# Transformer block: single-head attention and SiLU-gated feed-forward, both layer-normed

A Trainium2 kernel in Tile, and a series of changes to it. Each change is traced through the code, then its result is given.

The kernel handles 2048 tokens as four groups of 512, in three phases: projections to Q, K and V, softmax attention with output projection, and the gated feed-forward. TensorE multiplies operands that `split` stores as a high and a low half, three matmuls per product in `mm3`, into eight PSUM banks. Scores of 16 key blocks per group go through a ring of 24 `st` buffers, where `soft_step` subtracts the maximum, exponentiates and splits them ahead of `attend`. Large constant tiles such as `a1`, `a2`, `f4` and `f2` are renamed from phase to phase, and stacked pools are released so that later ones take their space. Tile dependencies, traced in code order, supply all the waits between engines and DMAs.

## The reference

~~~python
import numpy as np
import jax
import jax.numpy as jnp
def _softmax(x, axis=-1):
    return jax.nn.softmax(x, axis=axis)
def _gelu(x):
    return jax.nn.gelu(x, approximate=True)
def _silu(x):
    return jax.nn.silu(x)
def _sigmoid(x):
    return jax.nn.sigmoid(x)
def _layernorm(x, axis=-1, eps=1e-05):
    m = jnp.mean(x, axis=axis, keepdims=True)
    v = jnp.var(x, axis=axis, keepdims=True)
    return (x - m) / jnp.sqrt(v + eps)
def _scatter_add(tgt, idx, src, axis=0):
    return tgt.at[idx].add(src)
def _segment_sum(src, seg, n):
    return jax.ops.segment_sum(src, seg, n)
kernel_name = 'mk_sandwich_d1_jaxref_r4_050e3d'
def setup_inputs(seed: int=0):
    np.random.seed(seed)
    _w = jnp.asarray
    def _L0_attn_setup():
        import jax, jax.numpy as jnp
        import numpy as np
        H = 1024
        D = H // 4
        key = jax.random.key(seed)
        k1, k2, k3, k4, k5 = jax.random.split(key, 5)
        x = jax.random.normal(k1, (4, 1024, H), dtype=jnp.float32)
        s_in = 1.0 / np.sqrt(H)
        Wqkv = jax.random.normal(k2, (H, 3 * D), dtype=jnp.float32) * s_in
        bqkv = jax.random.normal(k3, (3 * D,), dtype=jnp.float32) * 0.01
        Wo = jax.random.normal(k4, (D, H), dtype=jnp.float32) * (1.0 / np.sqrt(D))
        bo = jax.random.normal(k5, (H,), dtype=jnp.float32) * 0.01
        return {'x': x, 'Wqkv': Wqkv, 'bqkv': bqkv, 'Wo': Wo, 'bo': bo}
    _L0_attn_in = _L0_attn_setup()
    def _L0_ffn_setup():
        import jax, jax.numpy as jnp
        import numpy as np
        D = 1024
        F = 2752
        B, S = (4, 512)
        key = jax.random.key(seed)
        k_x, k_g, k_u, k_d = jax.random.split(key, 4)
        scale = 0.02
        return {'x': jax.random.normal(k_x, (B, S, D), dtype=jnp.float32), 'W_gate': jax.random.normal(k_g, (F, D), dtype=jnp.float32) * scale, 'W_up': jax.random.normal(k_u, (F, D), dtype=jnp.float32) * scale, 'W_down': jax.random.normal(k_d, (D, F), dtype=jnp.float32) * scale}
    _L0_ffn_in = _L0_ffn_setup()
    _d = {'L0_attn_x': _L0_attn_in['x'], 'L0_attn_Wqkv': _L0_attn_in['Wqkv'], 'L0_attn_bqkv': _L0_attn_in['bqkv'], 'L0_attn_Wo': _L0_attn_in['Wo'], 'L0_attn_bo': _L0_attn_in['bo'], 'L0_ffn_W_gate': _L0_ffn_in['W_gate'], 'L0_ffn_W_up': _L0_ffn_in['W_up'], 'L0_ffn_W_down': _L0_ffn_in['W_down']}
    _x0 = _d['L0_attn_x']
    _d['L0_attn_x'] = jax.random.normal(jax.random.fold_in(jax.random.key(seed), 1), (1, 2048, 1024), dtype=_x0.dtype)
    del _x0
    return _d
def reference(L0_attn_x, L0_attn_Wqkv, L0_attn_bqkv, L0_attn_Wo, L0_attn_bo, L0_ffn_W_gate, L0_ffn_W_up, L0_ffn_W_down):
    def _L0_attn_ref(x, Wqkv, bqkv, Wo, bo):
        import jax, jax.numpy as jnp
        import numpy as np
        H = 1024
        D = H // 4
        B, S, C = x.shape
        d = C // 4
        qkv = jnp.einsum('bsc,cf->bsf', x, Wqkv) + bqkv
        qkv = qkv.reshape(B, S, 3, d)
        q, k, v = (qkv[:, :, 0], qkv[:, :, 1], qkv[:, :, 2])
        scale = 1.0 / jnp.sqrt(jnp.float32(d)).astype(x.dtype)
        attn = jnp.einsum('bqd,bkd->bqk', q, k) * scale
        attn = jax.nn.softmax(attn, axis=-1)
        out = jnp.einsum('bqk,bkd->bqd', attn, v)
        return jnp.einsum('bqd,dc->bqc', out, Wo) + bo
    def _L0_ffn_ref(x, W_gate, W_up, W_down):
        import jax, jax.numpy as jnp
        import numpy as np
        D = 1024
        F = 2752
        B, S = (4, 512)
        out_shape = x.shape[:-1] + (W_down.shape[0],)
        xt = x.reshape(-1, x.shape[-1])
        up = xt @ W_up.T
        gate = jax.nn.silu(xt @ W_gate.T)
        y = gate * up @ W_down.T
        return y.reshape(out_shape)
    x = L0_attn_x
    x = x + _layernorm(_L0_attn_ref(_layernorm(x, axis=-1), L0_attn_Wqkv, L0_attn_bqkv, L0_attn_Wo, L0_attn_bo), axis=-1)
    x = x + _layernorm(_L0_ffn_ref(_layernorm(x, axis=-1), L0_ffn_W_gate, L0_ffn_W_up, L0_ffn_W_down), axis=-1)
    return x
_drawn_inputs = setup_inputs
def setup_inputs(seed=0):
    import zlib
    import numpy as np
    out = dict(_drawn_inputs(seed))
    spreads = {}
    factors = {}
    for name, (base, spread) in spreads.items():
        noise = np.random.default_rng([zlib.crc32(name.encode()), seed]).standard_normal(out[name].shape)
        drawn = base * np.exp(spread * noise) if base else spread * noise
        out[name] = jnp.asarray(drawn.astype(out[name].dtype))
    for name, factor in factors.items():
        out[name] = (out[name] * factor).astype(out[name].dtype)
    return out
~~~

## The kernel

This version passes the check below.

~~~python
from contextlib import ExitStack
import concourse.bass as bass
import concourse.tile as tile
from concourse import mybir
from concourse.masks import make_identity
from concourse._compat import with_exitstack
F32 = mybir.dt.float32
F32R = mybir.dt.float32r
AF = mybir.ActivationFunctionType
ALU = mybir.AluOpType
AX = mybir.AxisListType
PSUM = bass.MemoryType.PSUM
P = 128
T = 2048
C = 1024
D = 256
F = 2752
NT = T // P
NC_ = C // P
G = 512
NG = T // G
TB = G // P
FB = F // P
FR = F - FB * P
NKB = T // P
EPS = 1e-5
@with_exitstack
def block_kernel(ctx, tc, x, wqk, wv, bqk, bv, wo, bo, wgu, wlast, wd, out):
    nc = tc.nc
    def pool(name, side=None, **kw):
        return tc.alloc_tile_pool(name=name, bufs=1, side=side, reuse_waits="tile", **kw)
    def tl(p, shape, dt, name):
        return p.tile(shape, dt, tag=name, name=name, bufs=1)
    cpool = pool("const")
    ident = tl(cpool, [P, P], F32, "ident")
    make_identity(nc, ident)
    bqk_s = tl(cpool, [P, 4], F32, "bqk_s")
    bv_s = tl(cpool, [P, D], F32, "bv_s")
    bo_s = tl(cpool, [P, C], F32, "bo_s")
    mhalf = tl(cpool, [P, 1], F32, "mhalf")
    nc.vector.memset(mhalf, -0.5)
    ones = tl(cpool, [P, 2], F32, "ones")
    nc.vector.memset(ones, 1.0)
    NSM = 10
    small = [tl(cpool, [P, 32], F32, f"small{i}") for i in range(NSM)]
    small_n = [0]
    def small_tile():
        small_n[0] += 1
        return small[small_n[0] % NSM]
    bank_pool = pool("banks", space=PSUM)
    bank = [tl(bank_pool, [P, 512], F32, f"bank{i}") for i in range(8)]
    dram = ctx.enter_context(tc.tile_pool(name="dram", bufs=1, space=bass.MemoryType.DRAM))
    q_d = [tl(dram, [P, 2, G], F32, f"q_d{g}") for g in range(NG)]
    x1_d = [tl(dram, [P, C], F32, f"x1_d{t}") for t in range(NT)]
    a1 = tl(cpool, [P, 8, 2, 512], F32R, "a1")
    a2 = tl(cpool, [P, 8, 2, 512], F32R, "a2")
    f4 = [tl(cpool, [P, C], F32, f"f4_{i}") for i in range(5)]
    f2 = [tl(cpool, [P, 512], F32, f"f2_{i}") for i in range(5)]
    rpool = pool("right", side="right")
    kx = tl(rpool, [P, 8, 2, 512], F32R, "kx")
    wvo = tl(rpool, [P, 4, 2, 512], F32R, "wvo")
    qa = tl(rpool, [P, 2, 2, 512], F32R, "qa")
    def slot(t, i):
        return t[:, i, :, :]
    def f32(ap):
        return ap.bitcast(F32)
    def split(hi, lo, src, lo_engine=None):
        nc.scalar.copy(hi, src)
        (lo_engine or nc.vector).tensor_tensor(lo, src, f32(hi), ALU.subtract)
    def norm_stats(halves):
        s = small_tile()
        for i, h in enumerate(halves):
            nc.vector.bn_stats(s[:, 6 * i : 6 * i + 6], h)
        return norm_finish(s)
    def norm_finish(s):
        nc.vector.bn_aggr(s[:, 12:14], s[:, 0:12])
        nc.gpsimd.tensor_scalar(s[:, 14:15], s[:, 13:14], EPS, None, ALU.add)
        nc.gpsimd.tensor_tensor(s[:, 15:16], s[:, 14:15], mhalf, ALU.pow)
        return s[:, 12:13], s[:, 15:16], s
    def norm_rows(t):
        m, r, _ = norm_stats([t[:, 0:512], t[:, 512:1024]])
        nc.vector.tensor_scalar(t, t, m, r, ALU.subtract, ALU.mult)
    def transpose_rows(t, dst, tb, banks):
        for hf in range(2):
            b = banks[hf]
            for j in range(4):
                cb = 4 * hf + j
                nc.tensor.transpose(b[:, j * P : (j + 1) * P], t[:, cb * P : (cb + 1) * P], ident)
            src = b.rearrange("p (j t) -> p j t", j=4)
            cols = slice(tb * P, (tb + 1) * P)
            split(dst[:, 4 * hf : 4 * hf + 4, 0, cols], dst[:, 4 * hf : 4 * hf + 4, 1, cols], src)
    def mm3(o, w, m, first, last):
        nc.tensor.matmul(o, w[0], m[0], start=first, stop=False)
        nc.tensor.matmul(o, w[0], m[1], start=False, stop=False)
        nc.tensor.matmul(o, w[1], m[0], start=False, stop=last)
    def kT(d, g):
        return slot(kx, 4 * d + g)
    vt = a1.rearrange("p a b c -> p (a b c)").rearrange("p (k h d) -> p k h d", h=2, d=D)
    xin, wraw, qst = f4[0:3], f4[3:5], f2[0:2]
    vst = [f2[4][:, 0:D], f2[4][:, D:]]
    wv_s = wvo.rearrange("p a b c -> p (a b c)").rearrange("p (k h d) -> p k h d", h=2, d=D)
    wqk_pool = pool("wqk", side="right")
    wqk_s = [tl(wqk_pool, [P, 8, 2, P], F32R, f"wqk{i}") for i in range(4)]
    x0_pool = pool("x0")
    xT = [tl(x0_pool, [P, 8, 2, G], F32R, "xT0"), a2]
    def load_x(t):
        nc.sync.dma_start(xin[t % 3], x[t * P : (t + 1) * P, :])
    raw_n = [0]
    def load_wqk(i):
        r = wraw[raw_n[0] % 2].rearrange("p (c f) -> p c f", f=P)
        raw_n[0] += 1
        nc.scalar.dma_start(r, wqk[i])
        split(wqk_s[i][:, :, 0, :], wqk_s[i][:, :, 1, :], r)
    def load_wv(i):
        r = wraw[raw_n[0] % 2].rearrange("p (c f) -> p c f", f=D)
        raw_n[0] += 1
        nc.scalar.dma_start(r, wv[:, 4 * i : 4 * i + 4, :])
        split(wv_s[:, 4 * i : 4 * i + 4, 0, :], wv_s[:, 4 * i : 4 * i + 4, 1, :], r)
    def prep1(t, banks):
        norm_rows(xin[t % 3])
        transpose_rows(xin[t % 3], xT[(t // TB) % 2], t % TB, banks)
        if t + 3 < NT:
            load_x(t + 3)
    def qk(g, i, b):
        xg = xT[g % 2]
        for c in range(8):
            mm3(b, (wqk_s[i][:, c, 0, :], wqk_s[i][:, c, 1, :]), (xg[:, c, 0, :], xg[:, c, 1, :]), c == 0, c == 7)
        if i < 2 or g == 0:
            dst = kT(i, g) if i < 2 else qa[:, i - 2, :, :]
            nc.scalar.activation(dst[:, 0, :], b, AF.Identity, bias=bqk_s[:, i : i + 1])
            nc.vector.scalar_tensor_tensor(dst[:, 1, :], b, bqk_s[:, i : i + 1], f32(dst[:, 0, :]), ALU.add, ALU.subtract)
        else:
            s = qst[i % 2]
            nc.scalar.activation(s, b, AF.Identity, bias=bqk_s[:, i : i + 1])
            nc.sync.dma_start(q_d[g][:, i - 2, :], s)
    def v_block(g, tb, b):
        xg = xT[g % 2]
        cols = slice(tb * P, (tb + 1) * P)
        for c in range(8):
            nc.tensor.matmul(b, xg[:, c, 0, cols], wv_s[:, c, :, :].rearrange("p a f -> p (a f)"), start=(c == 0), stop=False)
            nc.tensor.matmul(b[:, D:], xg[:, c, 1, cols], wv_s[:, c, 0, :], start=False, stop=(c == 7))
        k = g * TB + tb
        s = vst[tb % 2]
        nc.vector.tensor_tensor(s, b[:, :D], bv_s, ALU.add)
        nc.vector.tensor_tensor(s, b[:, D:], s, ALU.add)
        split(vt[:, k, 0, :], vt[:, k, 1, :], s)
    load_x(0)
    load_wv(0)
    load_x(1)
    load_wv(1)
    load_x(2)
    nc.scalar.dma_start(bv_s, bv.partition_broadcast(P))
    nc.scalar.dma_start(bqk_s, bqk)
    for tb in range(TB):
        prep1(tb, (bank[2 * (tb % 2)], bank[2 * (tb % 2) + 1]))
        load_wqk(tb)
        v_block(0, tb, bank[6 + tb % 2])
    nc.scalar.dma_start(bo_s, bo.partition_broadcast(P))
    NS = 24
    NPS = 8
    LAG = 2
    qraw = f4[4].rearrange("p (d q) -> p d q", d=2)
    qs, st, ps = [qa, None], [None] * NS, [None] * NPS
    mx, acc = f2[0:2], f2[3:5]
    oT = a2[:, 0:2, :, :]
    xr, at = f4[0:2], f4[2:4]
    wo_s = wvo.rearrange("p a b c -> p (a b c)").rearrange("p (d h c) -> p d h c", d=2, h=2)
    def stile(g, kb):
        return st[(16 * g + kb + 8) % NS]
    def pslot(g, kb):
        return ps[(16 * g + kb) % NPS]
    def q_load(g):
        nc.sync.dma_start(qraw, q_d[g])
        q = qs[g % 2]
        nc.gpsimd.tensor_copy(q[:, :, 0, :], qraw)
        nc.gpsimd.tensor_tensor(q[:, :, 1, :], qraw, f32(q[:, :, 0, :]), ALU.subtract)
    def scores(g, kb):
        b = bank[kb % 4]
        q = qs[g % 2]
        cols = slice((kb % 4) * P, (kb % 4 + 1) * P)
        for d in range(2):
            k = kT(d, kb // 4)
            mm3(b, (k[:, 0, cols], k[:, 1, cols]), (q[:, d, 0, :], q[:, d, 1, :]), d == 0, d == 1)
        nc.scalar.copy(stile(g, kb), b)
        if kb == 1:
            nc.vector.tensor_tensor(mx[g % 2], b, stile(g, 0), ALU.max)
        elif kb > 1:
            nc.vector.tensor_tensor(mx[g % 2], b, mx[g % 2], ALU.max)
    def max_rows(g, b):
        for j in range(4):
            nc.tensor.transpose(b[:, j * P : (j + 1) * P], mx[g % 2][:, j * P : (j + 1) * P], ident)
        s = small_tile()
        nc.vector.tensor_reduce(s[:, 0:4], b.rearrange("p (j k) -> p j k", j=4), AX.X, ALU.max)
        nc.vector.tensor_copy(mx[g % 2].rearrange("p (j k) -> p j k", j=4), s[:, 0:4].unsqueeze(2).to_broadcast([P, 4, P]))
    def max_cols(g, b):
        for j in range(4):
            nc.tensor.transpose(b[:, j * P : (j + 1) * P], mx[g % 2][:, j * P : (j + 1) * P], ident)
        nc.scalar.copy(mx[g % 2], b)
    def shift_exp(n):
        g, kb = divmod(n, NKB)
        s = stile(g, kb)
        tc.keep_in_program_order(nc.vector.tensor_tensor(s, s, mx[g % 2], ALU.subtract))
        nc.scalar.activation(s, s, AF.Exp, scale=1.0 / 16.0)
    def split_p(n):
        g, kb = divmod(n, NKB)
        s, p = stile(g, kb), pslot(g, kb)
        split(p[:, 0, :], p[:, 1, :], s)
        if kb == 1:
            nc.gpsimd.tensor_tensor(acc[g % 2], s, stile(g, 0), ALU.add)
        elif kb > 1:
            nc.gpsimd.tensor_tensor(acc[g % 2], s, acc[g % 2], ALU.add)
    soft_n = [0, 0]
    def soft_step(limit):
        if soft_n[0] < min(limit + LAG, NG * NKB):
            shift_exp(soft_n[0])
            soft_n[0] += 1
        if soft_n[1] < limit and soft_n[1] <= soft_n[0] - LAG or soft_n[0] == NG * NKB and soft_n[1] < limit:
            split_p(soft_n[1])
            soft_n[1] += 1
    def attend(g, kb):
        p = pslot(g, kb)
        for d in range(2):
            cols = slice(d * P, (d + 1) * P)
            mm3(bank[4 + d], (vt[:, kb, 0, cols], vt[:, kb, 1, cols]), (p[:, 0, :], p[:, 1, :]), kb == 0, kb == NKB - 1)
    def attend_out():
        for d in range(2):
            split(oT[:, d, 0, :], oT[:, d, 1, :], bank[4 + d])
    def proj(g):
        b = bank[4]
        for tb in range(TB):
            nc.tensor.matmul(b[:, 2 * tb : 2 * tb + 2], acc[g % 2][:, tb * P : (tb + 1) * P], ones, start=True, stop=True)
        rs = small_tile()
        nc.vector.reciprocal(rs[:, 0:8], b[:, 0:8])
        for tb in range(TB):
            i = g * TB + tb
            xt, a = xr[tb % 2], at[tb % 2]
            nc.sync.dma_start(xt, x[i * P : (i + 1) * P, :])
            for h in range(2):
                b = bank[(6, 0, 2, 6)[tb] + h]
                cols = slice(h * 512, h * 512 + 512)
                tok = slice(tb * P, (tb + 1) * P)
                for d in range(2):
                    mm3(b, (oT[:, d, 0, tok], oT[:, d, 1, tok]), (wo_s[:, d, 0, cols], wo_s[:, d, 1, cols]), d == 0, d == 1)
                nc.vector.scalar_tensor_tensor(a[:, cols], b, rs[:, 2 * tb : 2 * tb + 1], bo_s[:, cols], ALU.mult, ALU.add)
            m, r, s = norm_stats([a[:, 0:512], a[:, 512:1024]])
            nc.gpsimd.tensor_scalar(s[:, 16:17], m, r, -1.0, ALU.mult, ALU.mult)
            nc.scalar.activation(a, a, AF.Identity, bias=s[:, 16:17], scale=r)
            nc.gpsimd.tensor_tensor(xt, xt, a, ALU.add)
            nc.sync.dma_start(x1_d[i], xt)
    for g in range(NG):
        for i in range(4):
            qk(g, i, bank[4 + i % 2])
            if g + 1 < NG:
                prep1((g + 1) * TB + i, (bank[2 * (i % 2)], bank[2 * (i % 2) + 1]))
        if 0 < g < NG - 1:
            for tb in range(TB):
                v_block(g, tb, bank[6 + tb % 2])
    x0_pool.release()
    wqk_pool.release()
    spool = pool("s")
    qp_pool = pool("qp", side="right")
    qb = tl(qp_pool, [P, 2, 2, 512], F32R, "qb")
    p01 = tl(qp_pool, [P, 2, 2, 512], F32R, "p01")
    xi = [tl(qp_pool, [P, C], F32, f"xi{i}") for i in range(4)]
    for i in range(NS):
        st[i] = xi[i // 2][:, (i % 2) * 512 : (i % 2) * 512 + 512] if i < 8 else tl(spool, [P, 512], F32, f"st{i}")
    qs[1] = qb
    for i in range(NPS):
        ps[i] = slot(p01, i) if i < 2 else slot(a2, i)
    for kb in range(NKB):
        scores(0, kb)
    q_load(1)
    for tb in range(TB):
        v_block(NG - 1, tb, bank[6 + tb % 2])
        if tb == 1:
            max_rows(0, bank[4])
        if tb == 3:
            max_cols(0, bank[5])
    for d in range(2):
        nc.scalar.dma_start(xr[d], wo[d * P : (d + 1) * P, :])
        split(wo_s[:, d, 0, :], wo_s[:, d, 1, :], xr[d])
    def load_x1(t):
        nc.sync.dma_start(xi[t % 4], x1_d[t])
    def prep3(t, banks):
        xt = xi[t % 4]
        norm_rows(xt)
        transpose_rows(xt, kx, t % TB, banks)
    for g in range(NG):
        if g + 1 < NG:
            for kb in range(NKB):
                scores(g + 1, kb)
                if kb >= 4:
                    soft_step(g * NKB + NPS)
            if g + 2 < NG:
                q_load(g + 2)
        if g > 0:
            proj(g - 1)
        for kb in range(NKB):
            attend(g, kb)
            if g + 1 < NG and kb == 3:
                max_rows(g + 1, bank[6])
            if g + 1 < NG and kb == 5:
                max_cols(g + 1, bank[7])
            soft_step(g * NKB + kb + 1 + NPS)
            if g == NG - 2 and kb == 8:
                for tb in range(TB):
                    load_x1(tb)
            if g == NG - 1 and kb % 3 == 2 and kb < 12:
                tb = kb // 3
                prep3(tb, (bank[2 * (tb % 2)], bank[2 * (tb % 2) + 1]))
        attend_out()
    spool.release()
    spool = pool("p3")
    NW = 4
    NR = 2
    wt = [tl(spool, [P, 8, 2, P], F32R, f"wt{i}") for i in range(2)]
    wt += [t.rearrange("p a b c -> p (a b c)").rearrange("p (c h f) -> p c h f", h=2, f=P) for t in (qb, p01)]
    ht20 = tl(spool, [P, 2, 512], F32R, "ht20")
    ht21 = tl(spool, [P, 2, 512], F32R, "ht21")
    wdt = [tl(spool, [P, 2, 512], F32R, "wdt0"), slot(qa, 0), slot(qa, 1)]
    wr = [f4[4]] + [tl(spool, [P, C], F32, f"wr{i}") for i in range(1, NR)]
    wdr = f2[3:5]
    hs = f2[0:3]
    xo = xr
    y0 = [at[i // 2][:, (i % 2) * 512 : (i % 2) * 512 + 512] for i in range(4)]
    ht = [slot(a1, i) for i in range(8)] + [slot(a2, i) for i in range(8)] + [slot(wvo, i) for i in range(4)] + [ht20, ht21]
    w_n, wd_n = [0], [0]
    def load_w(src):
        i = w_n[0]
        w_n[0] += 1
        r, w = wr[i % NR].rearrange("p (c f) -> p c f", f=P), wt[i % NW]
        nc.sync.dma_start(r, src)
        split(w[:, :, 0, :], w[:, :, 1, :], r)
        return w
    def load_wd(fb, half, w=None):
        i = wd_n[0]
        wd_n[0] += 1
        r = wdr[i % 2]
        if w is None:
            w = wdt[i % 3]
        n = P if fb < FB else FR
        nc.sync.dma_start(r[:n, :], wd[fb * P : fb * P + n, half * 512 : half * 512 + 512])
        if fb < FB:
            split(w[:, 0, :], w[:, 1, :], r)
        else:
            split(w[0:FR, 0, :], w[FR : 2 * FR, 0, :], r[:FR, :])
        return w
    gu = {}
    gu[0] = (load_w(wgu[0, 0]), load_w(wgu[0, 1]))
    proj(NG - 1)
    xT3 = kx
    nc.vector.memset(f32(ht[FB]), 0.0)
    def gemm_gu(w, b):
        for c in range(8):
            mm3(b, (w[:, c, 0, :], w[:, c, 1, :]), (xT3[:, c, 0, :], xT3[:, c, 1, :]), c == 0, c == 7)
    h_n = [0]
    def gate_up(fb, mm, step):
        s = hs[h_n[0] % 3]
        h_n[0] += 1
        h = ht[fb]
        if fb < FB:
            bg, bu = mm[(2 * step) % 4], mm[(2 * step + 1) % 4]
            gemm_gu(gu[fb][0], bg)
            gemm_gu(gu[fb][1], bu)
            nc.scalar.activation(s, bg, AF.Silu)
            nc.vector.tensor_tensor(s, bu, s, ALU.mult)
            split(h[:, 0, :], h[:, 1, :], s)
        else:
            b = mm[(2 * step) % 4]
            gemm_gu(gu[fb][0], b)
            nc.scalar.activation(s[:FR, :], b[:FR, :], AF.Silu)
            nc.vector.tensor_tensor(s[:FR, :], b[FR : 2 * FR, :], s[:FR, :], ALU.mult)
            nc.scalar.copy(h[:FR, 0, :], s[:FR, :])
            nc.vector.tensor_copy(h[FR : 2 * FR, 0, :], s[:FR, :])
            nc.vector.tensor_tensor(h[:FR, 1, :], s[:FR, :], f32(h[:FR, 0, :]), ALU.subtract)
    def down(fb, w, acc):
        h = ht[fb]
        for tb in range(TB):
            cols = slice(tb * P, (tb + 1) * P)
            if fb < FB:
                mm3(acc[tb], (h[:, 0, cols], h[:, 1, cols]), (w[:, 0, :], w[:, 1, :]), fb == 0, False)
            else:
                nc.tensor.matmul(acc[tb], h[:, 0, cols], w[:, 0, :], start=False, stop=False)
                nc.tensor.matmul(acc[tb], h[:, 1, cols], w[:, 0, :], start=False, stop=True)
    for g in range(NG):
        mm = bank[0:4] if g % 2 == 0 else bank[4:8]
        acc = bank[4:8] if g % 2 == 0 else bank[0:4]
        for fb in range(FB + 1):
            if fb not in gu:
                gu[fb] = (load_w(wgu[fb, 0]), load_w(wgu[fb, 1])) if fb < FB else (load_w(wlast),)
            gate_up(fb, mm, fb)
            if fb > 0:
                down(fb - 1, load_wd(fb - 1, 0), acc)
        gu = {}
        down(FB, load_wd(FB, 0), acc)
        for tb in range(TB):
            nc.vector.tensor_copy(y0[tb], acc[tb])
        if g + 1 < NG:
            for tb in range(TB):
                load_x1((g + 1) * TB + tb)
        for fb in range(FB + 1):
            down(fb, load_wd(fb, 1), mm)
            if g + 1 < NG and fb >= 4 and fb % 4 == 0 and fb // 4 <= TB:
                tb = fb // 4 - 1
                prep3((g + 1) * TB + tb, (acc[2 * (tb % 2)], acc[2 * (tb % 2) + 1]))
        if g + 1 < NG:
            gu[0] = (load_w(wgu[0, 0]), load_w(wgu[0, 1]))
        for tb in range(TB):
            t = g * TB + tb
            xt = xo[t % 2]
            nc.sync.dma_start(xt, x1_d[t])
            m, r, s = norm_stats([y0[tb], mm[tb]])
            nc.gpsimd.tensor_scalar(s[:, 16:17], m, r, -1.0, ALU.mult, ALU.mult)
            z = hs[h_n[0] % 3]
            h_n[0] += 1
            nc.scalar.activation(z, mm[tb], AF.Identity, bias=s[:, 16:17], scale=r)
            nc.vector.tensor_scalar(y0[tb], y0[tb], m, r, ALU.subtract, ALU.mult)
            nc.vector.tensor_tensor(xt[:, 512:], xt[:, 512:], z, ALU.add)
            nc.gpsimd.tensor_tensor(xt[:, :512], xt[:, :512], y0[tb], ALU.add)
            nc.sync.dma_start(out[t * P : (t + 1) * P, :], xt)
    spool.release()
    qp_pool.release()
    rpool.release()
    bank_pool.release()
    cpool.release()
def kernel(L0_attn_x, L0_attn_Wqkv, L0_attn_bqkv, L0_attn_Wo, L0_attn_bo, L0_ffn_W_gate, L0_ffn_W_up, L0_ffn_W_down):
    import numpy as np
    import concourse.bacc as bacc
    from concourse.bass_utils import run_bass_kernel_spmd
    def blocks(w):
        return w.reshape(NC_, P, -1, P).transpose(2, 1, 0, 3)
    x, w, b = np.asarray(L0_attn_x), np.asarray(L0_attn_Wqkv), np.asarray(L0_attn_bqkv)
    wgt, wut = np.asarray(L0_ffn_W_gate).T, np.asarray(L0_ffn_W_up).T
    arrays = {
        "x": x.reshape(T, C),
        "wqk": blocks(np.concatenate([w[:, D : 2 * D], w[:, :D]], axis=1)),
        "wv": w[:, 2 * D :].reshape(NC_, P, D).transpose(1, 0, 2),
        "bqk": np.concatenate([b[D : 2 * D], b[:D]]).reshape(4, P).T,
        "bv": b[2 * D :],
        "wo": np.asarray(L0_attn_Wo),
        "bo": np.asarray(L0_attn_bo),
        "wgu": np.stack([blocks(wgt[:, : FB * P]), blocks(wut[:, : FB * P])], axis=1),
        "wlast": blocks(np.concatenate([wgt[:, FB * P :], wut[:, FB * P :]], axis=1))[0],
        "wd": np.asarray(L0_ffn_W_down).T,
    }
    arrays = {n: np.ascontiguousarray(a) for n, a in arrays.items()}
    nc = bacc.Bacc("TRN2", target_bir_lowering=False, num_devices=1, dynamic_dma_scratch_size=2048)
    args = [nc.dram_tensor(n, a.shape, mybir.dt.from_np(a.dtype), kind="ExternalInput").ap() for n, a in arrays.items()]
    out = nc.dram_tensor("out", (T, C), F32, kind="ExternalOutput").ap()
    with tile.TileContext(nc) as tc:
        block_kernel(tc, *args, out)
    r = run_bass_kernel_spmd(nc, [arrays], core_ids=[0])
    return r.results[0]["out"].reshape(x.shape)
~~~

## The check

Each version is built for the chip and then run in the instruction-level simulator with its race detector on. The run must end, and the outputs must be finite and agree with the reference within bounds. A version can fail by a data race (a PSUM bank conflict among them), a semaphore race, a deadlock, NaN or inf, wrong values, a read of memory that it has not written, or a refusal by the build. The simulator fills memory that was never written with NaN and refuses most reads of bytes that still belong to an earlier tile. Tile gives a tile its slot at its first write; tiles of one tag take their slots in the order in which the code first writes them, while other ready work may be reordered; a deadlock over slots is found when the kernel is built.

## Change 1, to the kernel above

~~~diff
--- before.py
+++ after.py
@@ -97,7 +97,7 @@
         return slot(kx, 4 * d + g)
     vt = a1.rearrange("p a b c -> p (a b c)").rearrange("p (k h d) -> p k h d", h=2, d=D)
     xin, wraw, qst = f4[0:3], f4[3:5], f2[0:2]
-    vst = [f2[4][:, 0:D], f2[4][:, D:]]
+    vst = [f2[2][:, 0:D], f2[2][:, D:]]
     wv_s = wvo.rearrange("p a b c -> p (a b c)").rearrange("p (k h d) -> p k h d", h=2, d=D)
     wqk_pool = pool("wqk", side="right")
     wqk_s = [tl(wqk_pool, [P, 8, 2, P], F32R, f"wqk{i}") for i in range(4)]
@@ -447,7 +447,7 @@
     nc = bacc.Bacc("TRN2", target_bir_lowering=False, num_devices=1, dynamic_dma_scratch_size=2048)
     args = [nc.dram_tensor(n, a.shape, mybir.dt.from_np(a.dtype), kind="ExternalInput").ap() for n, a in arrays.items()]
     out = nc.dram_tensor("out", (T, C), F32, kind="ExternalOutput").ap()
-    with tile.TileContext(nc) as tc:
+    with tile.TileContext(nc, schedule_with_timeline_sim=True) as tc:
         block_kernel(tc, *args, out)
     r = run_bass_kernel_spmd(nc, [arrays], core_ids=[0])
     return r.results[0]["out"].reshape(x.shape)
~~~

The `vst` staging halves move from `f2[4]` to `f2[2]`, and the `TileContext` is built with `schedule_with_timeline_sim=True`. Two things are to be checked: whether the order that the scheduler then chooses lets every pool release and later first write, such as those of `x0_pool` and `spool`, complete without deadlock, and whether `f2[2]` has no other live contents whenever `v_block` stages through `vst`.

`tl` passes `tag=name` and `bufs=1`, and the names are distinct, so no two tiles wait for one slot within a tag. Only the space of a released pool changes owner. `xT0` is touched by `prep1`, `qk` and `v_block` for groups 0 and 2, and the `wqk` tiles by `load_wqk` and `qk`; all stand before the two releases. The late `v_block(NG - 1, ...)` uses `xT[1]`, which is `a2` in `cpool`. `st[8]` to `st[23]` are last used by `split_p(63)`, at `kb` 7 of the last group, before `spool.release()`; `proj(NG - 1)` reads none of them. Each new first write waits only for lines above it, whichever ready instruction is picked, so no circle closes.

During projection and softmax, `qst` and `mx` are `f2[0:2]` and `acc` is `f2[3:5]`. The other name over `f2[2]` is `hs[2]`, first written by `gate_up` at `fb` 2, after all sixteen `v_block` calls. The halves alternate by `tb % 2`, and a rewrite waits for both reads in `split`. `vst` has the buffer to itself.

Verdict: it passes the check.

Result: the version passed the check.

## Change 2, to the kernel above

~~~diff
--- before.py
+++ after.py
@@ -181,11 +181,12 @@
         for d in range(2):
             k = kT(d, kb // 4)
             mm3(b, (k[:, 0, cols], k[:, 1, cols]), (q[:, d, 0, :], q[:, d, 1, :]), d == 0, d == 1)
-        nc.scalar.copy(stile(g, kb), b)
-        if kb == 1:
-            nc.vector.tensor_tensor(mx[g % 2], b, stile(g, 0), ALU.max)
-        elif kb > 1:
-            nc.vector.tensor_tensor(mx[g % 2], b, mx[g % 2], ALU.max)
+        with tc.high_priority():
+            nc.scalar.copy(stile(g, kb), b)
+            if kb == 1:
+                nc.vector.tensor_tensor(mx[g % 2], b, stile(g, 0), ALU.max)
+            elif kb > 1:
+                nc.vector.tensor_tensor(mx[g % 2], b, mx[g % 2], ALU.max)
     def max_rows(g, b):
         for j in range(4):
             nc.tensor.transpose(b[:, j * P : (j + 1) * P], mx[g % 2][:, j * P : (j + 1) * P], ident)
@@ -199,7 +200,7 @@
     def shift_exp(n):
         g, kb = divmod(n, NKB)
         s = stile(g, kb)
-        tc.keep_in_program_order(nc.vector.tensor_tensor(s, s, mx[g % 2], ALU.subtract))
+        (nc.vector.tensor_tensor(s, s, mx[g % 2], ALU.subtract))
         nc.scalar.activation(s, s, AF.Exp, scale=1.0 / 16.0)
     def split_p(n):
         g, kb = divmod(n, NKB)
@@ -261,9 +262,9 @@
     qp_pool = pool("qp", side="right")
     qb = tl(qp_pool, [P, 2, 2, 512], F32R, "qb")
     p01 = tl(qp_pool, [P, 2, 2, 512], F32R, "p01")
-    xi = [tl(qp_pool, [P, C], F32, f"xi{i}") for i in range(4)]
+    s2pool = pool("s2", side="right")
     for i in range(NS):
-        st[i] = xi[i // 2][:, (i % 2) * 512 : (i % 2) * 512 + 512] if i < 8 else tl(spool, [P, 512], F32, f"st{i}")
+        st[i] = tl(s2pool if i < 8 else spool, [P, 512], F32, f"st{i}")
     qs[1] = qb
     for i in range(NPS):
         ps[i] = slot(p01, i) if i < 2 else slot(a2, i)
@@ -303,6 +304,9 @@
                 max_cols(g + 1, bank[7])
             soft_step(g * NKB + kb + 1 + NPS)
             if g == NG - 2 and kb == 8:
+                s2pool.release()
+                s3pool = pool("s3", side="right")
+                xi = [tl(s3pool, [P, C], F32, f"xi{i}") for i in range(4)]
                 for tb in range(TB):
                     load_x1(tb)
             if g == NG - 1 and kb % 3 == 2 and kb < 12:
@@ -395,9 +399,6 @@
         down(FB, load_wd(FB, 0), acc)
         for tb in range(TB):
             nc.vector.tensor_copy(y0[tb], acc[tb])
-        if g + 1 < NG:
-            for tb in range(TB):
-                load_x1((g + 1) * TB + tb)
         for fb in range(FB + 1):
             down(fb, load_wd(fb, 1), mm)
             if g + 1 < NG and fb >= 4 and fb % 4 == 0 and fb // 4 <= TB:
@@ -419,6 +420,7 @@
             nc.gpsimd.tensor_tensor(xt[:, :512], xt[:, :512], y0[tb], ALU.add)
             nc.sync.dma_start(out[t * P : (t + 1) * P, :], xt)
     spool.release()
+    s3pool.release()
     qp_pool.release()
     rpool.release()
     bank_pool.release()
~~~

Score evacuation gets high priority, `keep_in_program_order` goes, `st[0]` to `st[7]` move to `s2pool`, `xi` to a later `s3pool`, and the feed-forward loop's `load_x1` calls are removed. Two things are to be checked: whether every use of `st[0]` to `st[7]` precedes `s2pool.release()`, and whether `xi[t % 4]` holds the rows of `x1_d[t]` each time `prep3` normalises it.

`stile` sends step n = 16g + kb to `st[(16 * g + kb + 8) % NS]`, so `st[0]` to `st[7]` serve steps 16 to 23 and 40 to 47, while 48 to 63 land in `st[8]` to `st[23]`. `soft_n[1]` is 40 when group 2 starts attending and gains one per pass, so `split_p(47)` is traced at `kb` 7. `s2pool.release()` follows at `kb == 8`. Every use for steps 16 to 23 and 40 to 47 precedes it, and the priority changes leave tile dependencies in force.

`load_x1` is now called only there, with `tb` 0 to 3, so `xi[0]` to `xi[3]` receive `x1_d[0]` to `x1_d[3]`. The last attention group normalises them in place. The feed-forward loop then calls `prep3((g + 1) * TB + tb, ...)` with t from 4 to 15, and `xi[t % 4]` still holds block `t % 4`.

`transpose_rows` therefore puts tokens 0 to 511 into `kx` again for groups 1, 2 and 3. The residual is read from the right `x1_d[t]`, so rows 512 to 2047 of `out` receive the feed-forward term of other tokens.

Verdict: it gives wrong values.

Result: the version gave wrong values.

~~~text
output 0 (1, 2048, 1024): relative error 7.011e-01 (under 2e-2 is asked for); farthest at (0, 658, 268): -3.2644739151000977 for 3.67771577835083
~~~

## Change 3, to the kernel above

~~~diff
--- before.py
+++ after.py
@@ -97,7 +97,7 @@
         return slot(kx, 4 * d + g)
     vt = a1.rearrange("p a b c -> p (a b c)").rearrange("p (k h d) -> p k h d", h=2, d=D)
     xin, wraw, qst = f4[0:3], f4[3:5], f2[0:2]
-    vst = [f2[4][:, 0:D], f2[4][:, D:]]
+    vst = [f2[2][:, 0:D], f2[2][:, D:]]
     wv_s = wvo.rearrange("p a b c -> p (a b c)").rearrange("p (k h d) -> p k h d", h=2, d=D)
     wqk_pool = pool("wqk", side="right")
     wqk_s = [tl(wqk_pool, [P, 8, 2, P], F32R, f"wqk{i}") for i in range(4)]
@@ -156,17 +156,16 @@
         load_wqk(tb)
         v_block(0, tb, bank[6 + tb % 2])
     nc.scalar.dma_start(bo_s, bo.partition_broadcast(P))
-    NS = 24
+    NS = 23
     NPS = 8
-    LAG = 2
     qraw = f4[4].rearrange("p (d q) -> p d q", d=2)
     qs, st, ps = [qa, None], [None] * NS, [None] * NPS
-    mx, acc = f2[0:2], f2[3:5]
+    mx, mb, acc = f2[0:2], f2[2], f2[3:5]
     oT = a2[:, 0:2, :, :]
     xr, at = f4[0:2], f4[2:4]
     wo_s = wvo.rearrange("p a b c -> p (a b c)").rearrange("p (d h c) -> p d h c", d=2, h=2)
     def stile(g, kb):
-        return st[(16 * g + kb + 8) % NS]
+        return st[(16 * g + kb + 5) % NS]
     def pslot(g, kb):
         return ps[(16 * g + kb) % NPS]
     def q_load(g):
@@ -191,32 +190,20 @@
             nc.tensor.transpose(b[:, j * P : (j + 1) * P], mx[g % 2][:, j * P : (j + 1) * P], ident)
         s = small_tile()
         nc.vector.tensor_reduce(s[:, 0:4], b.rearrange("p (j k) -> p j k", j=4), AX.X, ALU.max)
-        nc.vector.tensor_copy(mx[g % 2].rearrange("p (j k) -> p j k", j=4), s[:, 0:4].unsqueeze(2).to_broadcast([P, 4, P]))
+        nc.vector.tensor_copy(mb.rearrange("p (j k) -> p j k", j=4), s[:, 0:4].unsqueeze(2).to_broadcast([P, 4, P]))
     def max_cols(g, b):
         for j in range(4):
-            nc.tensor.transpose(b[:, j * P : (j + 1) * P], mx[g % 2][:, j * P : (j + 1) * P], ident)
-        nc.scalar.copy(mx[g % 2], b)
-    def shift_exp(n):
-        g, kb = divmod(n, NKB)
-        s = stile(g, kb)
-        tc.keep_in_program_order(nc.vector.tensor_tensor(s, s, mx[g % 2], ALU.subtract))
+            nc.tensor.transpose(b[:, j * P : (j + 1) * P], mb[:, j * P : (j + 1) * P], ident)
+        nc.scalar.copy(mb, b)
+    def soft(g, kb):
+        s, p = stile(g, kb), pslot(g, kb)
+        nc.vector.tensor_tensor(s, s, mb, ALU.subtract)
         nc.scalar.activation(s, s, AF.Exp, scale=1.0 / 16.0)
-    def split_p(n):
-        g, kb = divmod(n, NKB)
-        s, p = stile(g, kb), pslot(g, kb)
         split(p[:, 0, :], p[:, 1, :], s)
         if kb == 1:
             nc.gpsimd.tensor_tensor(acc[g % 2], s, stile(g, 0), ALU.add)
         elif kb > 1:
             nc.gpsimd.tensor_tensor(acc[g % 2], s, acc[g % 2], ALU.add)
-    soft_n = [0, 0]
-    def soft_step(limit):
-        if soft_n[0] < min(limit + LAG, NG * NKB):
-            shift_exp(soft_n[0])
-            soft_n[0] += 1
-        if soft_n[1] < limit and soft_n[1] <= soft_n[0] - LAG or soft_n[0] == NG * NKB and soft_n[1] < limit:
-            split_p(soft_n[1])
-            soft_n[1] += 1
     def attend(g, kb):
         p = pslot(g, kb)
         for d in range(2):
@@ -261,9 +248,9 @@
     qp_pool = pool("qp", side="right")
     qb = tl(qp_pool, [P, 2, 2, 512], F32R, "qb")
     p01 = tl(qp_pool, [P, 2, 2, 512], F32R, "p01")
-    xi = [tl(qp_pool, [P, C], F32, f"xi{i}") for i in range(4)]
+    s2pool = pool("s2", side="right")
     for i in range(NS):
-        st[i] = xi[i // 2][:, (i % 2) * 512 : (i % 2) * 512 + 512] if i < 8 else tl(spool, [P, 512], F32, f"st{i}")
+        st[i] = tl(s2pool if i < 8 else spool, [P, 512], F32, f"st{i}")
     qs[1] = qb
     for i in range(NPS):
         ps[i] = slot(p01, i) if i < 2 else slot(a2, i)
@@ -279,43 +266,52 @@
     for d in range(2):
         nc.scalar.dma_start(xr[d], wo[d * P : (d + 1) * P, :])
         split(wo_s[:, d, 0, :], wo_s[:, d, 1, :], xr[d])
-    def load_x1(t):
-        nc.sync.dma_start(xi[t % 4], x1_d[t])
     def prep3(t, banks):
-        xt = xi[t % 4]
+        xt = xi[t % 2]
+        nc.sync.dma_start(xt, x1_d[t])
         norm_rows(xt)
         transpose_rows(xt, kx, t % TB, banks)
     for g in range(NG):
+        done = 0
         if g + 1 < NG:
             for kb in range(NKB):
                 scores(g + 1, kb)
-                if kb >= 4:
-                    soft_step(g * NKB + NPS)
+                if g > 0 and kb == 2:
+                    max_rows(g, bank[6])
+                if g > 0 and kb == 4:
+                    max_cols(g, bank[7])
+                if kb >= 5 and done < NPS:
+                    soft(g, done)
+                    done += 1
             if g + 2 < NG:
                 q_load(g + 2)
+        else:
+            s2pool.release()
+            s3pool = pool("s3", side="right")
+            xi = [tl(s3pool, [P, C], F32, f"xi{i}") for i in range(2)]
+            ht20 = tl(s3pool, [P, 2, 512], F32R, "ht20")
+            max_rows(g, bank[6])
+            max_cols(g, bank[7])
+            while done < NPS:
+                soft(g, done)
+                done += 1
         if g > 0:
             proj(g - 1)
         for kb in range(NKB):
             attend(g, kb)
-            if g + 1 < NG and kb == 3:
-                max_rows(g + 1, bank[6])
-            if g + 1 < NG and kb == 5:
-                max_cols(g + 1, bank[7])
-            soft_step(g * NKB + kb + 1 + NPS)
-            if g == NG - 2 and kb == 8:
-                for tb in range(TB):
-                    load_x1(tb)
-            if g == NG - 1 and kb % 3 == 2 and kb < 12:
+            if done < NKB:
+                soft(g, done)
+                done += 1
+            if g == NG - 1 and kb % 3 == 1 and kb < 12:
                 tb = kb // 3
                 prep3(tb, (bank[2 * (tb % 2)], bank[2 * (tb % 2) + 1]))
         attend_out()
     spool.release()
     spool = pool("p3")
     NW = 4
-    NR = 2
+    NR = 3
     wt = [tl(spool, [P, 8, 2, P], F32R, f"wt{i}") for i in range(2)]
     wt += [t.rearrange("p a b c -> p (a b c)").rearrange("p (c h f) -> p c h f", h=2, f=P) for t in (qb, p01)]
-    ht20 = tl(spool, [P, 2, 512], F32R, "ht20")
     ht21 = tl(spool, [P, 2, 512], F32R, "ht21")
     wdt = [tl(spool, [P, 2, 512], F32R, "wdt0"), slot(qa, 0), slot(qa, 1)]
     wr = [f4[4]] + [tl(spool, [P, C], F32, f"wr{i}") for i in range(1, NR)]
@@ -395,9 +391,6 @@
         down(FB, load_wd(FB, 0), acc)
         for tb in range(TB):
             nc.vector.tensor_copy(y0[tb], acc[tb])
-        if g + 1 < NG:
-            for tb in range(TB):
-                load_x1((g + 1) * TB + tb)
         for fb in range(FB + 1):
             down(fb, load_wd(fb, 1), mm)
             if g + 1 < NG and fb >= 4 and fb % 4 == 0 and fb // 4 <= TB:
@@ -419,6 +412,7 @@
             nc.gpsimd.tensor_tensor(xt[:, :512], xt[:, :512], y0[tb], ALU.add)
             nc.sync.dma_start(out[t * P : (t + 1) * P, :], xt)
     spool.release()
+    s3pool.release()
     qp_pool.release()
     rpool.release()
     bank_pool.release()
~~~

The softmax becomes one `soft` step with a shared `mb`, `NS` drops to 23 with a new `stile` offset, and `s2pool` gives way to `s3pool` in the last group. Two things are to be checked: whether `max_rows` overwrites `mb` only after the previous group's last `soft`, and whether no `stile` of the last group lies in `s2pool` once that pool is released.

`soft` for steps 8 to 15 of a group runs in its attend loop, and `max_rows(g, bank[6])` comes one iteration later, at `kb == 2` of the next score loop or in the `else` branch. These writes of `mb` come after its last reader. Group 0 fares worse, because `mb` is `f2[2]` and so is `vst`. `max_rows(0, bank[4])` writes `mb` at `tb` 1, `v_block(3, 2)` and `v_block(3, 3)` then stage V over both halves, and `max_cols(0, bank[5])` transposes those values. Group 0 therefore subtracts staged V and not its maxima.

Step 48 maps to 53 % 23 = 7, so `soft(3, 0)` works on `st[7]` after `s2pool.release()`. A tile's space is handed on only after all accessors of that tile, so no score is lost there.

The ring harms every group. Steps 23 apart share a buffer, so `scores(g + 1, kb)` overwrites step `kb - 7` of group g once `kb` reaches 7. `soft(g, done)` runs at `kb` 5 to 12 and stops at `done < NPS`, that is after steps 0 to 7. At `kb` 15 the copy hits step 8, still raw: `stile(0, 8)` and `stile(1, 15)` are both `st[13]`. `soft(0, 8)` then exponentiates group 1's scores less group 0's `mb`, in place, and `soft(1, 15)` later processes that result again. Groups 0 to 2 lose key block 8, groups 1 to 3 key block 15.

Verdict: it gives wrong values.

Result: the version gave wrong values.

~~~text
output 0 (1, 2048, 1024): relative error 1.804e-01 (under 2e-2 is asked for); farthest at (0, 1227, 711): 4.394305229187012 for 1.6729509830474854
~~~

## Change 4, on top of change 1

~~~diff
--- before.py
+++ after.py
@@ -97,7 +97,7 @@
         return slot(kx, 4 * d + g)
     vt = a1.rearrange("p a b c -> p (a b c)").rearrange("p (k h d) -> p k h d", h=2, d=D)
     xin, wraw, qst = f4[0:3], f4[3:5], f2[0:2]
-    vst = [f2[2][:, 0:D], f2[2][:, D:]]
+    vst = [f2[4][:, 0:D], f2[4][:, D:]]
     wv_s = wvo.rearrange("p a b c -> p (a b c)").rearrange("p (k h d) -> p k h d", h=2, d=D)
     wqk_pool = pool("wqk", side="right")
     wqk_s = [tl(wqk_pool, [P, 8, 2, P], F32R, f"wqk{i}") for i in range(4)]
~~~

The `vst` staging halves return from `f2[2]` to `f2[4]`, while `schedule_with_timeline_sim=True` stays on. Two things are to be checked: whether the first write of `acc[1]`, which is also `f2[4]`, comes after the last read of `vst` by `v_block`, and whether the order that the scheduler chooses lets every pool release and later first write complete without deadlock.

`v_block` writes a half of `f2[4]` on VectorE, and `split` reads it on ScalarE and VectorE. The last of sixteen calls is `v_block(NG - 1, 3)`, ahead of the softmax loop. `acc[1]` is first written by `split_p(17)`, step 1 of group 1. `soft_n[1]` is 8 when group 0 starts attending and gains one per pass, so that write is traced at `kb` 9. It adds `s` and `stile(g, 0)` and reads no old contents. Both names are views of the one tile `f2_4`, so the GpSimd write waits for those reads under any schedule.

On the left, `x0_pool` hands its space to the pool `"s"`. `scores(0, 0)` writes `st[8]` after the last readers of `xT0`, which are `qk` and `v_block` of group 2. On the right, `qb` is first written by `q_load(1)`, after `qk(3, 3)` has read the `wqk` tiles. The `"p3"` tiles follow `split_p(63)`, traced before `spool.release()`. Every awaited instruction is traced before the write that waits for it, and each tag has one tile, so no circle forms.

Verdict: it passes the check.

Result: the version passed the check.

## Change 5, to the kernel above

~~~diff
--- before.py
+++ after.py
@@ -97,7 +97,7 @@
         return slot(kx, 4 * d + g)
     vt = a1.rearrange("p a b c -> p (a b c)").rearrange("p (k h d) -> p k h d", h=2, d=D)
     xin, wraw, qst = f4[0:3], f4[3:5], f2[0:2]
-    vst = [f2[4][:, 0:D], f2[4][:, D:]]
+    vst = [f2[2][:, 0:D], f2[2][:, D:]]
     wv_s = wvo.rearrange("p a b c -> p (a b c)").rearrange("p (k h d) -> p k h d", h=2, d=D)
     wqk_pool = pool("wqk", side="right")
     wqk_s = [tl(wqk_pool, [P, 8, 2, P], F32R, f"wqk{i}") for i in range(4)]
@@ -158,10 +158,10 @@
     nc.scalar.dma_start(bo_s, bo.partition_broadcast(P))
     NS = 24
     NPS = 8
-    LAG = 2
     qraw = f4[4].rearrange("p (d q) -> p d q", d=2)
     qs, st, ps = [qa, None], [None] * NS, [None] * NPS
-    mx, acc = f2[0:2], f2[3:5]
+    mx, mxb, acc = f2[0], f2[1], f2[2:4]
+    mb = f2[4]
     oT = a2[:, 0:2, :, :]
     xr, at = f4[0:2], f4[2:4]
     wo_s = wvo.rearrange("p a b c -> p (a b c)").rearrange("p (d h c) -> p d h c", d=2, h=2)
@@ -191,32 +191,20 @@
             nc.tensor.transpose(b[:, j * P : (j + 1) * P], mx[g % 2][:, j * P : (j + 1) * P], ident)
         s = small_tile()
         nc.vector.tensor_reduce(s[:, 0:4], b.rearrange("p (j k) -> p j k", j=4), AX.X, ALU.max)
-        nc.vector.tensor_copy(mx[g % 2].rearrange("p (j k) -> p j k", j=4), s[:, 0:4].unsqueeze(2).to_broadcast([P, 4, P]))
+        nc.vector.tensor_copy(mb.rearrange("p (j k) -> p j k", j=4), s[:, 0:4].unsqueeze(2).to_broadcast([P, 4, P]))
     def max_cols(g, b):
         for j in range(4):
-            nc.tensor.transpose(b[:, j * P : (j + 1) * P], mx[g % 2][:, j * P : (j + 1) * P], ident)
-        nc.scalar.copy(mx[g % 2], b)
-    def shift_exp(n):
-        g, kb = divmod(n, NKB)
-        s = stile(g, kb)
-        tc.keep_in_program_order(nc.vector.tensor_tensor(s, s, mx[g % 2], ALU.subtract))
+            nc.tensor.transpose(b[:, j * P : (j + 1) * P], mb[:, j * P : (j + 1) * P], ident)
+        nc.scalar.copy(mb, b)
+    def soft(g, kb):
+        s, p = stile(g, kb), pslot(g, kb)
+        nc.vector.tensor_tensor(s, s, mb, ALU.subtract)
         nc.scalar.activation(s, s, AF.Exp, scale=1.0 / 16.0)
-    def split_p(n):
-        g, kb = divmod(n, NKB)
-        s, p = stile(g, kb), pslot(g, kb)
         split(p[:, 0, :], p[:, 1, :], s)
         if kb == 1:
             nc.gpsimd.tensor_tensor(acc[g % 2], s, stile(g, 0), ALU.add)
         elif kb > 1:
             nc.gpsimd.tensor_tensor(acc[g % 2], s, acc[g % 2], ALU.add)
-    soft_n = [0, 0]
-    def soft_step(limit):
-        if soft_n[0] < min(limit + LAG, NG * NKB):
-            shift_exp(soft_n[0])
-            soft_n[0] += 1
-        if soft_n[1] < limit and soft_n[1] <= soft_n[0] - LAG or soft_n[0] == NG * NKB and soft_n[1] < limit:
-            split_p(soft_n[1])
-            soft_n[1] += 1
     def attend(g, kb):
         p = pslot(g, kb)
         for d in range(2):
@@ -261,9 +249,9 @@
     qp_pool = pool("qp", side="right")
     qb = tl(qp_pool, [P, 2, 2, 512], F32R, "qb")
     p01 = tl(qp_pool, [P, 2, 2, 512], F32R, "p01")
-    xi = [tl(qp_pool, [P, C], F32, f"xi{i}") for i in range(4)]
+    s2pool = pool("s2", side="right")
     for i in range(NS):
-        st[i] = xi[i // 2][:, (i % 2) * 512 : (i % 2) * 512 + 512] if i < 8 else tl(spool, [P, 512], F32, f"st{i}")
+        st[i] = tl(s2pool if i < 7 else spool, [P, 512], F32, f"st{i}")
     qs[1] = qb
     for i in range(NPS):
         ps[i] = slot(p01, i) if i < 2 else slot(a2, i)
@@ -279,43 +267,52 @@
     for d in range(2):
         nc.scalar.dma_start(xr[d], wo[d * P : (d + 1) * P, :])
         split(wo_s[:, d, 0, :], wo_s[:, d, 1, :], xr[d])
-    def load_x1(t):
-        nc.sync.dma_start(xi[t % 4], x1_d[t])
     def prep3(t, banks):
-        xt = xi[t % 4]
+        xt = xi[t % 2]
+        nc.sync.dma_start(xt, x1_d[t])
         norm_rows(xt)
         transpose_rows(xt, kx, t % TB, banks)
     for g in range(NG):
+        done = 0
         if g + 1 < NG:
             for kb in range(NKB):
                 scores(g + 1, kb)
-                if kb >= 4:
-                    soft_step(g * NKB + NPS)
+                if g > 0 and kb == 2:
+                    max_rows(g, bank[6])
+                if g > 0 and kb == 4:
+                    max_cols(g, bank[7])
+                if kb >= 5 and done < NPS:
+                    soft(g, done)
+                    done += 1
             if g + 2 < NG:
                 q_load(g + 2)
+        else:
+            s2pool.release()
+            s3pool = pool("s3", side="right")
+            xi = [tl(s3pool, [P, C], F32, f"xi{i}") for i in range(2)]
+            ht20 = tl(s3pool, [P, 2, 512], F32R, "ht20")
+            max_rows(g, bank[6])
+            max_cols(g, bank[7])
+            while done < NPS:
+                soft(g, done)
+                done += 1
         if g > 0:
             proj(g - 1)
         for kb in range(NKB):
             attend(g, kb)
-            if g + 1 < NG and kb == 3:
-                max_rows(g + 1, bank[6])
-            if g + 1 < NG and kb == 5:
-                max_cols(g + 1, bank[7])
-            soft_step(g * NKB + kb + 1 + NPS)
-            if g == NG - 2 and kb == 8:
-                for tb in range(TB):
-                    load_x1(tb)
-            if g == NG - 1 and kb % 3 == 2 and kb < 12:
+            if done < NKB:
+                soft(g, done)
+                done += 1
+            if g == NG - 1 and kb % 3 == 1 and kb < 12:
                 tb = kb // 3
                 prep3(tb, (bank[2 * (tb % 2)], bank[2 * (tb % 2) + 1]))
         attend_out()
     spool.release()
     spool = pool("p3")
     NW = 4
-    NR = 2
+    NR = 3
     wt = [tl(spool, [P, 8, 2, P], F32R, f"wt{i}") for i in range(2)]
     wt += [t.rearrange("p a b c -> p (a b c)").rearrange("p (c h f) -> p c h f", h=2, f=P) for t in (qb, p01)]
-    ht20 = tl(spool, [P, 2, 512], F32R, "ht20")
     ht21 = tl(spool, [P, 2, 512], F32R, "ht21")
     wdt = [tl(spool, [P, 2, 512], F32R, "wdt0"), slot(qa, 0), slot(qa, 1)]
     wr = [f4[4]] + [tl(spool, [P, C], F32, f"wr{i}") for i in range(1, NR)]
@@ -395,9 +392,6 @@
         down(FB, load_wd(FB, 0), acc)
         for tb in range(TB):
             nc.vector.tensor_copy(y0[tb], acc[tb])
-        if g + 1 < NG:
-            for tb in range(TB):
-                load_x1((g + 1) * TB + tb)
         for fb in range(FB + 1):
             down(fb, load_wd(fb, 1), mm)
             if g + 1 < NG and fb >= 4 and fb % 4 == 0 and fb // 4 <= TB:
@@ -419,6 +413,7 @@
             nc.gpsimd.tensor_tensor(xt[:, :512], xt[:, :512], y0[tb], ALU.add)
             nc.sync.dma_start(out[t * P : (t + 1) * P, :], xt)
     spool.release()
+    s3pool.release()
     qp_pool.release()
     rpool.release()
     bank_pool.release()
~~~

The softmax becomes one `soft` step with a shared `mb`, the `f2` buffers are reassigned among `vst`, `mx`, `mxb`, `acc` and `mb`, and `s2pool` gives way to `s3pool` in the last group. Two things are to be checked: whether `mx[g % 2]` names a full `[P, 512]` buffer in `scores` and `max_rows`, and whether no last-group `stile` lies in the released `s2pool`.

`mx` is now `f2[0]`, one tile of shape `[P, 512]`, where the code above had a list of two tiles. An integer index on a tile selects along its first dimension, so `mx[g % 2]` with g = 0 is row 0 alone: a view with one dimension of 512 elements. `scores(0, 0)` does not use it. `scores(0, 1)` is the first that does, in `nc.vector.tensor_tensor(mx[g % 2], b, stile(g, 0), ALU.max)`. The output's leading dimension, which stands for partitions, is 512, while `b` and `stile(0, 0)` have P = 128. The three operands cannot be one elementwise instruction.

`max_rows` holds a second fault, since `mx[g % 2][:, j * P : (j + 1) * P]` asks two dimensions of that view; it is traced after the `scores(0, kb)` loop, so the first is met before it. `soft` reads `mb`, the whole of `f2[4]`.

`stile` keeps its offset 8, so the last group's steps 48 to 63 use `st[8]` to `st[23]`, and `s2pool` holds only `st[0]` to `st[6]`. That place is sound, but tracing stops at `scores(0, 1)`.

Verdict: the build refuses it.

Result: the version was refused by the build.

~~~text
AssertionError: tensor_tensor partition size mismatch: AP[0] has 512 partitions, AP[1] has 128 partitions
  line 446, in kernel: block_kernel(tc, *args, out)
  line 259, in block_kernel: scores(0, kb)
  line 186, in scores: nc.vector.tensor_tensor(mx[g % 2], b, stile(g, 0), ALU.max)
~~~
